# A change to a kernel

A Trainium2 kernel in Tile for eight cores. Each change is traced through the code before it is run; then its result is given, and at the end why.

## The inputs

From the reference program:

~~~python
kernel_name = 'mk_xattn_ffn_d1_seqx_r4_a1f975'
~~~

The reference program's inputs, by name, type and shape, before any split over the cores:

~~~text
x: bfloat16 [4, 512, 512]
ctx_1024: bfloat16 [4, 512, 256]
L0_xattn_Wq: bfloat16 [512, 512]
L0_xattn_bq: bfloat16 [512]
L0_xattn_Wk: bfloat16 [256, 512]
L0_xattn_bk: bfloat16 [512]
L0_xattn_Wv: bfloat16 [256, 512]
L0_xattn_bv: bfloat16 [512]
L0_xattn_Wkv_dca: bfloat16 [256, 1024]
L0_xattn_bkv_dca: bfloat16 [1024]
L0_xattn_qn_w: bfloat16 [32]
L0_xattn_qn_b: bfloat16 [32]
L0_xattn_kn_w: bfloat16 [32]
L0_xattn_kn_b: bfloat16 [32]
L0_xattn_kn_dca_w: bfloat16 [32]
L0_xattn_kn_dca_b: bfloat16 [32]
L0_xattn_Wo: bfloat16 [512, 512]
L0_xattn_bo: bfloat16 [512]
L0_ffn_gate_w: bfloat16 [64, 512]
L0_ffn_w_gate: bfloat16 [64, 352, 512]
L0_ffn_w_up: bfloat16 [64, 352, 512]
L0_ffn_w_down: bfloat16 [64, 512, 352]
L0_ffn_sh_gate: bfloat16 [704, 512]
L0_ffn_sh_up: bfloat16 [704, 512]
L0_ffn_sh_down: bfloat16 [512, 704]
~~~

## The kernel

This version passes the check below. Parts that the changes do not touch are left out, as marked.

~~~python
from contextlib import ExitStack
import concourse.bass as bass
from concourse import mybir
from concourse.masks import make_identity
BF = mybir.dt.bfloat16
F32 = mybir.dt.float32
I32 = mybir.dt.int32
ALU = mybir.AluOpType
ACTF = mybir.ActivationFunctionType
AX = mybir.AxisListType
RG = [list(range(8))]
CORES = ("core_a", "core_b", "hbm")
D, H, HD, NK, NDCA = 512, 16, 32, 496, 16
NE, F, CAP, FS = 8, 352, 384, 704
NT = 16
FT = [(0, 128), (128, 128), (256, 96)]
ST = [(i * 128, min(128, FS - i * 128)) for i in range(6)]
DUMMY = 2048
def input_shard_spec():
    return {
        "x": (("core_a", "core_b"), "hbm", None),
        "ctx_1024": (("core_a", "core_b"), None, None),
        "L0_ffn_w_gate": (CORES, None, None),
        "L0_ffn_w_up": (CORES, None, None),
        "L0_ffn_w_down": (CORES, None, None),
    }
def kernel(tc, ins, outs):
    nc = tc.nc
    out = outs[0]
    V, S, G, PE = nc.vector, nc.scalar, nc.gpsimd, nc.tensor
    A = {k.replace("L0_xattn_", "").replace("L0_ffn_", ""): v for k, v in ins.items()}
    ydram = nc.dram_tensor("ydram", [2048 + CAP, D], BF, kind="Internal")
    xall = nc.dram_tensor("xall", [2048, D], BF, kind="Internal")
    with ExitStack() as es:
        cst = es.enter_context(tc.sbuf_pool(name="cst", bufs=1))
        wts = es.enter_context(tc.sbuf_pool(name="wts", bufs=1))
        ptr = es.enter_context(tc.psum_pool(name="ptr", bufs=2))
        S.preload_act_table_set("natural_log_exp_and_others")
        pid = V.partition_id()
        p1 = es.enter_context(ExitStack())
        stg = p1.enter_context(tc.sbuf_pool(name="stg", bufs=4))
        at = p1.enter_context(tc.sbuf_pool(name="at", bufs=1))
        tmp = p1.enter_context(tc.sbuf_pool(name="tmp", bufs=2))
        pb = p1.enter_context(tc.psum_pool(name="pb", bufs=2))
        cb = at.tile([128, 4, 256], BF, name="cb")
        nc.sync.dma_start(out=cb[:], in_=A["ctx_1024"][0, :, :].rearrange("(a p) d -> p a d", p=128))
        xb = at.tile([128, 2, D], BF, name="xb")
        nc.sync.dma_start(out=xb[:], in_=A["x"][0, :, :].rearrange("(a p) d -> p a d", p=128))
        wkv = at.tile([128, 2, 2, D], BF, name="wkv")
        nc.scalar.dma_start(out=wkv[:, :, 0, :], in_=A["Wk"][:, :].rearrange("(a p) d -> p a d", p=128))
        nc.scalar.dma_start(out=wkv[:, :, 1, :], in_=A["Wv"][:, :].rearrange("(a p) d -> p a d", p=128))
        wq = at.tile([128, 4, D], BF, name="wq")
        nc.sync.dma_start(out=wq[:], in_=A["Wq"][:, :].rearrange("(a p) d -> p a d", p=128))
        aff0 = at.tile([6, 32], BF, name="aff0")
        for i, nm in enumerate(("qn_w", "qn_b", "kn_w", "kn_b", "kn_dca_w", "kn_dca_b")):
            nc.scalar.dma_start(out=aff0[i:i + 1, :], in_=A[nm][:].unsqueeze(0))
        wdc = at.tile([128, 2, 1024], BF, name="wdc")
        nc.scalar.dma_start(out=wdc[:], in_=A["Wkv_dca"][:, :].rearrange("(a p) d -> p a d", p=128))
        ident = cst.tile([128, 128], BF, name="ident")
        make_identity(nc, ident[:])
        brow = at.tile([1, 3072], BF, name="brow")
        for nm, o, n in (("bk", 512, 512), ("bv", 1024, 512), ("bq", 0, 512), ("bkv_dca", 1536, 1024), ("bo", 2560, 512)):
            nc.gpsimd.dma_start(out=brow[:, o:o + n], in_=A[nm][:].unsqueeze(0))
        ones = cst.tile([128, 128], BF, name="ones")
        V.memset(ones[:], 1.0)
        onesr = at.tile([1, 512], BF, name="onesr")
        V.memset(onesr[:], 1.0)
        epsc = cst.tile([128, 2], F32, name="epsc")
        V.memset(epsc[:, 0:1], 1e-5)
        V.memset(epsc[:, 1:2], 1e-6)
        hmn = at.tile([128, 128], BF, name="hmn")
        V.memset(hmn[:], 0.0)
        for r in range(4):
            V.memset(hmn[32 * r:32 * r + 32, 32 * r:32 * r + 32], 1.0 / HD)
        selj = cst.tile([16, 8, 16], BF, name="selj")
        G.memset(selj[:], 1.0)
        G.affine_select(out=selj[:], in_=selj[:], compare_op=ALU.is_equal, fill=0.0, base=0, pattern=[[0, 8], [1, 16]], channel_multiplier=-1)
        bmask = cst.tile([128, 8, 32], BF, name="bmask")
        G.memset(bmask[:], 1.0)
        G.affine_select(out=bmask[:], in_=bmask[:], compare_op=ALU.is_ge, fill=0.0, base=0, pattern=[[-16, 8], [0, 32]], channel_multiplier=1)
        G.affine_select(out=bmask[:], in_=bmask[:], compare_op=ALU.is_ge, fill=0.0, base=15, pattern=[[16, 8], [0, 32]], channel_multiplier=-1)
        dve_only = [False]
        def evac(o, i, k):
            if dve_only[0] or k % 3 < 2:
                V.tensor_copy(o, i)
            else:
                S.copy(o, i)
        cnt = [0]
        def next_evac(o, i):
            evac(o, i, cnt[0])
            cnt[0] += 1
        wgT = wts.tile([128, 4, NE * F], BF, name="wgT")
        wuT = wts.tile([128, 4, NE * F], BF, name="wuT")
        wdT = wts.tile([128, NE, 3, D], BF, name="wdT")
        shT = wts.tile([128, 2, 4, FS], BF, name="shT")
        sdT = wts.tile([128, 6, D], BF, name="sdT")
        def weight_units():
            for i, nm in enumerate(("sh_gate", "sh_up")):
                t = stg.tile([128, 6, D], BF, name="sg")
                nc.sync.dma_start(out=t[:, 0:5, :], in_=A[nm][0:640, :].rearrange("(a p) d -> p a d", p=128))
                nc.sync.dma_start(out=t[:64, 5, :], in_=A[nm][640:704, :])
                for f2 in range(3):
                    n = 256 if f2 < 2 else 192
                    ps = ptr.tile([128, 4, 256], BF, name="tr")
# ... lines 105 to 111 left out
            t = stg.tile([128, 4, FS], BF, name="sg")
            nc.sync.dma_start(out=t[:], in_=A["sh_down"][:, :].rearrange("(a p) f -> p a f", p=128))
            for f2 in range(3):
                ps = ptr.tile([128, 2, 512], BF, name="tr")
# ... lines 116 to 127 left out
            for c in range(4):
                t0, t1 = (0, 6, 12, 18, 22)[c], (0, 6, 12, 18, 22)[c + 1]
                for nm, dst in (("w_gate", wgT), ("w_up", wuT)):
                    t = stg.tile([128, 6, D], BF, name="sg")
                    src = A[nm][:, :, :].flatten_outer_dims()
                    nc.sync.dma_start(out=t[:, 0:t1 - t0, :], in_=src[t0 * 128:t1 * 128, :].rearrange("(a p) d -> p a d", p=128))
                    for tp in range(t0, t1, 2):
                        ps = ptr.tile([128, 4, 256], BF, name="tr")
# ... lines 136 to 140 left out
                t = stg.tile([128, 2, 4, F], BF, name="sg")
                src = A["w_down"][:, :, :].flatten_outer_dims()
                nc.sync.dma_start(out=t[:].rearrange("p e a f -> p (e a) f"), in_=src[c * 1024:(c + 1) * 1024, :].rearrange("(a p) f -> p a f", p=128))
                for e2 in range(2):
                    e = c * 2 + e2
                    ps = ptr.tile([128, 2, 512], BF, name="tr")
# ... lines 147 to 151 left out
                ps = ptr.tile([128, 2, 512], BF, name="tr")
# ... lines 153 to 157 left out
        units = weight_units()
        def pump(n=1):
            for _ in range(n):
                if next(units, "end") == "end":
                    return
        def row_norm(dst, src, eps, f32dst=None):
            st = tmp.tile([128, 2, 6], F32, name="st")
            mv = tmp.tile([128, 2, 2], F32, name="mv")
            for a in range(2):
                V.bn_stats(st[:, a, :], src[:, a, :])
                V.bn_aggr(mv[:, a, :], st[:, a, :])
            rs = tmp.tile([128, 2], F32, name="rs")
            ve = tmp.tile([128, 2], F32, name="ve")
            S.activation(ve[:], mv[:, :, 1], ACTF.Ln, bias=epsc[:, 0:1])
            S.activation(rs[:], ve[:], ACTF.Exp, scale=-0.5)
            for a in range(2):
                V.tensor_scalar(dst[:, a, :], src[:, a, :], mv[:, a, 0:1], rs[:, a:a + 1], ALU.subtract, ALU.mult)
        def transpose_rows(dst, src, k0=0):
            ps = ptr.tile([128, 4, 256], BF, name="tr")
            for a in range(2):
                for k in range(4):
                    PE.transpose(ps[:, k, a * 128:(a + 1) * 128], src[:, a, k * 128:(k + 1) * 128], ident[:])
            evac(dst[:], ps[:], k0)
        def centre(dst, src, groups, eng):
            sm = tmp.tile([src.shape[0], groups], F32, name="csm")
            mn = tmp.tile([src.shape[0], groups], F32, name="cmn")
            V.reduce_sum(sm[:], src, AX.X)
            V.tensor_scalar_mul(mn[:], sm[:], 1.0 / HD)
            m = mn[:]
            if len(src.shape) == 4:
                m = m.rearrange("p (a h) -> p a h", a=src.shape[1]).unsqueeze(3)
            else:
                m = m.unsqueeze(2)
            eng.tensor_tensor(dst, src, m.to_broadcast(list(src.shape)), ALU.subtract)
        cT = at.tile([128, 2, 512], BF, name="cT")
        psc = ptr.tile([128, 2, 512], BF, name="tr")
        for a in range(4):
            for k in range(2):
                PE.transpose(psc[:, k, a * 128:(a + 1) * 128], cb[:, a, k * 128:(k + 1) * 128], ident[:])
        V.tensor_copy(cT[:], psc[:])
        wkv5 = wkv[:].rearrange("p a f (h t d) -> p a (f h) t d", t=2, d=HD)
        wk3 = wkv[:].rearrange("p a f (h t d) -> p (a f h) t d", t=2, d=HD)[:, :, 0, :]
        wkc = at.tile([128, 2, H, HD], BF, name="wkc")
        centre(wkc[:].rearrange("p a h d -> p (a h) d"), wk3, 32, V)
        bkv5 = brow[:, 512:1536].rearrange("o (h t d) -> o h t d", t=2, d=HD)
        bkc = at.tile([1, H, HD], BF, name="bkc")
        centre(bkc[:], bkv5[:, :, 0, :], 16, V)
        xa = at.tile([128, 2, D], BF, name="xa")
        row_norm(xa, xb, 1e-5)
        xaT = at.tile([128, 4, 256], BF, name="xaT")
        transpose_rows(xaT, xa)
        wqc = wq
        centre(wqc[:].rearrange("p a (h d) -> p (a h) d", d=HD), wq[:].rearrange("p a (h d) -> p (a h) d", d=HD), 64, G)
        bqc = brow[:, 0:512].rearrange("o (h d) -> o h d", d=HD)
        centre(bqc, bqc, 16, V)
        aff4 = at.tile([6, 4, 32], BF, name="aff4")
        V.tensor_copy(aff4[:], aff0[:].unsqueeze(1).to_broadcast([6, 4, 32]))
        psa = ptr.tile([128, 6], BF, name="tr")
        PE.transpose(psa[:], aff4[:].rearrange("p a b -> p (a b)"), ident[:6, :6])
        aff = at.tile([128, 6], F32, name="aff")
        V.tensor_copy(aff[:], psa[:])
        sc = float(HD) ** -0.5
        V.tensor_scalar_mul(aff[:, 0:2], aff[:, 0:2], sc)
        vsb = at.tile([128, 4, H, HD + 1], BF, name="vsb")
        G.memset(vsb[:, :, :, HD:HD + 1], 1.0)
        kT = at.tile([128, 4, 512], BF, name="kT")
        G.memset(kT[:, :, NK:512], 0.0)
        qT = at.tile([128, 4, 256], BF, name="qT")
        def head_norm(dst, ps, pv, n, ac):
            sq = tmp.tile([128, 512], BF, name="hsq")
            S.square(sq[:, :n], ps)
            PE.matmul(pv, hmn[:], sq[:, :n], start=True, stop=True)
            rs = tmp.tile([128, 512], F32, name="hrs")
            S.activation(rs[:, :n], pv, ACTF.Ln, bias=epsc[:, 1:2])
            S.activation(rs[:, :n], rs[:, :n], ACTF.Exp, scale=-0.5)
            kn = tmp.tile([128, 512], BF, name="hkn")
            V.scalar_tensor_tensor(kn[:, :n], ps, aff[:, ac:ac + 1], rs[:, :n], ALU.mult, ALU.mult)
            return kn
        for b in range(4):
            ps = pb.tile([128, 2, 512], F32, name="big")
            for k in range(2):
                PE.matmul(ps[:, 0, :], wkc[:, k, 4 * b:4 * b + 4, :], cT[:, k, :], start=(k == 0), stop=False)
            PE.matmul(ps[:, 0, :], bkc[:, 4 * b:4 * b + 4, :], onesr[:], start=False, stop=True)
            kn = head_norm(None, ps[:, 0, :], ps[:, 1, :], 512, 2)
            V.tensor_scalar(kT[:, b, 0:NK], kn[:, 0:NK], aff[:, 3:4], None, ALU.add)
            pump(1)
        for b2 in range(2):
            ps = pb.tile([128, 2, 512], F32, name="big")
            for j in range(2):
                b = b2 * 2 + j
                o = ps[:, 0, j * 256:(j + 1) * 256]
                for k in range(4):
                    PE.matmul(o, wqc[:, k, b * 128:(b + 1) * 128], xaT[:, k, :], start=(k == 0), stop=False)
                PE.matmul(o, bqc[:, 4 * b:4 * b + 4, :], onesr[:, :256], start=False, stop=True)
            qn = head_norm(None, ps[:, 0, :], ps[:, 1, :], 512, 0)
            V.tensor_scalar(qT[:, 2 * b2:2 * b2 + 2, :], qn[:].rearrange("p (b t) -> p b t", b=2), aff[:, 1:2], None, ALU.add)
            pump(1)
        for kt in range(4):
            np_ = 128 if kt < 3 else NK - 384
            ps = pb.tile([128, 512], F32, name="sm")
            for k in range(2):
                PE.matmul(ps[:np_, :], cT[:, k, kt * 128:kt * 128 + np_], wkv5[:, k, :, 1, :], start=(k == 0), stop=False)
            PE.matmul(ps[:np_, :], ones[0:1, :np_], bkv5[:, :, 1, :], start=False, stop=True)
            S.copy(vsb[:np_, kt, :, 0:HD], ps[:np_, :].rearrange("p (h d) -> p h d", d=HD))
            pump(1)
        sqk = at.tile([128, 4, 512], BF, name="sqk")
        sqq = at.tile([128, 4, 256], BF, name="sqq")
        G.tensor_tensor(sqk[:], kT[:], kT[:], ALU.mult)
        G.tensor_tensor(sqq[:], qT[:], qT[:], ALU.mult)
        pn = pb.tile([128, 96], F32, name="sm")
        hs4 = hmn[:].rearrange("p (r d) -> p r d", d=HD)[:, :, 0]
        for b in range(4):
            for a in range(2):
                PE.matmul(pn[:, (a * 4 + b) * 4:(a * 4 + b) * 4 + 4], sqq[:, b, a * 128:(a + 1) * 128], hs4, start=True, stop=True)
            for kt in range(4):
                PE.matmul(pn[:, 32 + (kt * 4 + b) * 4:36 + (kt * 4 + b) * 4], sqk[:, b, kt * 128:(kt + 1) * 128], hs4, start=True, stop=True)
        mx = tmp.tile([128, 2], BF, name="mx")
        V.reduce_max(mx[:, 0:1], pn[:, 0:32], AX.X)
        V.reduce_max(mx[:, 1:2], pn[:, 32:96], AX.X)
        pmx = ptr.tile([1, 2, 128], BF, name="tr")
        for i in range(2):
            PE.transpose(pmx[:, i, :], mx[:, i:i + 1], ident[:])
        m2 = tmp.tile([1, 2], F32, name="m2")
        V.reduce_max(m2[:], pmx[:], AX.X)
        flag = at.tile([1, 1], I32, name="flag")
        V.tensor_scalar(flag[:], m2[:, 0:1], m2[:, 1:2], 70.0 * 70.0 / 1024.0, ALU.mult, ALU.is_gt)
        wdk = wdc[:, :, 0:512].rearrange("p a (h d) -> p a h d", d=HD)
        centre(wdk, wdk, 32, G)
        wdcc = wdc
        bdc = brow[:, 1536:2048].rearrange("o (h d) -> o h d", d=HD)
        centre(bdc, bdc, 16, V)
        psd = pb.tile([128, 2, 512], F32, name="big")
        for b in range(4):
            for k in range(2):
                PE.matmul(psd[:, 0, b * 16:(b + 1) * 16], wdcc[:, k, b * 128:(b + 1) * 128], cT[:, k, NK:512], start=(k == 0), stop=False)
            PE.matmul(psd[:, 0, b * 16:(b + 1) * 16], bdc[:, 4 * b:4 * b + 4, :], onesr[:, :16], start=False, stop=True)
        kdn = head_norm(None, psd[:, 0, :64], psd[:, 1, :64], 64, 4)
        bdk = at.tile([128, 4, 4, 16], BF, name="bdk")
        G.memset(bdk[:], 0.0)
        for r in range(4):
            V.tensor_scalar(bdk[32 * r:32 * r + 32, :, r, :], kdn[32 * r:32 * r + 32, :64].rearrange("p (b j) -> p b j", j=16), aff[32 * r:32 * r + 32, 5:6], None, ALU.add)
        psv0 = pb.tile([16, 512], F32, name="sm")
        for k in range(2):
            PE.matmul(psv0[:], cT[:, k, NK:512], wdc[:, k, 512:1024], start=(k == 0), stop=False)
        PE.matmul(psv0[:], ones[0:1, :16], brow[:, 2048:2560], start=False, stop=True)
        vd = at.tile([16, 512], BF, name="vd")
        S.copy(vd[:], psv0[:])
        bdv = at.tile([128, 2, 8, HD], BF, name="bdv")
        psv = pb.tile([128, 2, 256], F32, name="sm")
        for hf in range(2):
            PE.matmul(psv[:, hf, :], selj[:].rearrange("j h k -> j (h k)"), vd[:, hf * 256:(hf + 1) * 256], start=True, stop=True)
        for hf in range(2):
            V.tensor_tensor(bdv[:, hf, :, :], psv[:, hf, :].rearrange("p (h d) -> p h d", d=HD), bmask[:], ALU.mult)
        pss = pb.tile([128, 2, 256], F32, name="sm")
        for a in range(2):
            for b in range(4):
                PE.matmul(pss[:, a, b * 64:(b + 1) * 64], qT[:, b, a * 128:(a + 1) * 128], bdk[:, b, :, :], start=True, stop=True)
        sd3 = pss[:].rearrange("p a (h j) -> p (a h) j", j=16)
        md = tmp.tile([128, 32], F32, name="md")
        V.reduce_max(md[:], sd3, AX.X)
        sd = tmp.tile([128, 32, 16], F32, name="hrs")
        V.tensor_tensor(sd[:], sd3, md[:].unsqueeze(2).to_broadcast([128, 32, 16]), ALU.subtract)
        ed = tmp.tile([128, 32, 16], F32, name="hrs")
        S.activation(ed[:], sd[:], ACTF.Exp)
        zd = tmp.tile([128, 32], F32, name="zd")
        V.reduce_sum(zd[:], ed[:], AX.X)
        rd = tmp.tile([128, 32], F32, name="rd")
        V.reciprocal(rd[:], zd[:])
        pd = tmp.tile([128, 32, 16], BF, name="hkn")
        V.tensor_tensor(pd[:], ed[:], rd[:].unsqueeze(2).to_broadcast([128, 32, 16]), ALU.mult)
        pst = ptr.tile([128, 4, 128], BF, name="tr")
        pdT = at.tile([128, 4, 128], BF, name="pdT")
        for g in range(4):
            PE.transpose(pst[:, g, :], pd[:, g * 8:(g + 1) * 8, :], ident[:])
        V.tensor_copy(pdT[:], pst[:])
        cxd = at.tile([128, 2, 512], F32, name="cxd")
        psx = pb.tile([128, 2, 512], F32, name="big")
        for a in range(2):
            for hf in range(2):
                PE.matmul(psx[:, a, hf * 256:(hf + 1) * 256], pdT[:, a * 2 + hf, :], bdv[:, hf, :, :], start=True, stop=True)
        S.copy(cxd[:], psx[:])
        utri = cst.tile([128, 128], BF, name="utri")
        G.memset(utri[:], 1.0)
        G.affine_select(out=utri[:], in_=utri[:], compare_op=ALU.is_gt, fill=0.0, base=0, pattern=[[1, 128]], channel_multiplier=-1)
        iot = cst.tile([128, 128], BF, name="iot")
        G.iota(iot[:], pattern=[[1, 128]], base=0, channel_multiplier=0, allow_small_or_imprecise_dtypes=True)
        pcol = cst.tile([128, 1], F32, name="pcol")
        G.iota(pcol[:], pattern=[[0, 1]], base=0, channel_multiplier=1, allow_small_or_imprecise_dtypes=True)
        tcon = cst.tile([128, NT, NE, 3], BF, name="tcon")
        G.iota(tcon[:].rearrange("p t e j -> p t (e j)"), pattern=[[1, NT], [0, NE * 3]], base=1, channel_multiplier=0, allow_small_or_imprecise_dtypes=True)
        dumo = cst.tile([128, 3], F32, name="dumo")
        G.iota(dumo[:], pattern=[[128, 3]], base=DUMMY + 128, channel_multiplier=1, allow_small_or_imprecise_dtypes=True)
        zero = cst.tile([128, 1, D], BF, name="zero")
        G.memset(zero[:], 0.0)
        wo = at.tile([128, 4, D], BF, name="wo")
        nc.sync.dma_start(out=wo[:], in_=A["Wo"][:, :].rearrange("(a p) d -> p a d", p=128))
        gw = at.tile([64, D], BF, name="gw")
        nc.sync.dma_start(out=gw[:], in_=A["gate_w"][:, :])
        ctx = at.tile([128, 2, D], BF, name="wkc")
        dve_only[0] = True
        def pv_head(po, ptl, h):
            for a in range(2):
                for kt in range(4):
                    np_ = 128 if kt < 3 else NK - 384
                    PE.matmul(po[a][:, h % 8, :], ptl[:np_, kt, a * 128:(a + 1) * 128], vsb[:np_, kt, h, :], start=(kt == 0), stop=(kt == 3))
        def finish(po, hh):
            for a in range(2):
                rz = tmp.tile([128, 8], F32, name="rz")
                V.reciprocal(rz[:], po[a][:, :, HD])
                cm = tmp.tile([128, 8, HD], F32, name="cm")
                V.tensor_tensor(cm[:], po[a][:, :, 0:HD], rz[:].unsqueeze(2).to_broadcast([128, 8, HD]), ALU.mult)
                V.tensor_tensor(ctx[:, a, hh * 256:(hh + 1) * 256], cm[:].rearrange("p h d -> p (h d)"), cxd[:, a, hh * 256:(hh + 1) * 256], ALU.add)
        prev = None
        po = None
        for h in range(H):
            ps = pb.tile([128, 4, 256], F32, name="big")
            r = 32 * (h % 4)
            for kt in range(4):
                PE.matmul(ps[:, kt, :], kT[r:r + 32, h // 4, kt * 128:(kt + 1) * 128], qT[r:r + 32, h // 4, :], start=True, stop=True)
            ptl = tmp.tile([128, 4, 256], BF, name="ptl")
            S.activation(ptl[:], ps[:], ACTF.Exp)
            pump(1 + h % 2)
            if prev is not None:
                if prev[1] % 8 == 0:
                    po = [pb.tile([128, 8, HD + 1], F32, name="sm") for _ in range(2)]
# ... lines 383 to 386 left out
        pv_head(po, *prev)
        finish(po, 1)
        dve_only[0] = False
        unsafe = nc.values_load(flag[0:1, 0:1], min_val=0, max_val=1)
        with tc.If(unsafe != 0):
            sel = at.tile([128, 4, 128], BF, name="sel")
            nm = at.tile([128, 2, H], F32, name="nm")
            for a in range(2):
                for hp in range(8):
                    ps = pb.tile([128, 2, 512], F32, name="big")
                    for i in range(2):
                        h = hp * 2 + i
                        r = 32 * (h % 4)
                        PE.matmul(ps[:, i, 0:NK], qT[r:r + 32, h // 4, a * 128:(a + 1) * 128], kT[r:r + 32, h // 4, 0:NK], start=True, stop=True)
                    V.tensor_reduce(nm[:, a, hp * 2:hp * 2 + 2], ps[:, :, 0:NK], AX.X, ALU.max, negate=True)
            nmb = at.tile([128, 2, 4, 32], BF, name="nmb")
            G.memset(nmb[:, :, :, H:32], 0.0)
            for a in range(2):
                V.tensor_copy(nmb[:, a, :, 0:H], nm[:, a, :].unsqueeze(1).to_broadcast([128, 4, H]))
            pst = ptr.tile([128, 256], BF, name="tr")
            for a in range(2):
                PE.transpose(pst[:, a * 128:(a + 1) * 128], nmb[:, a, :, :], ident[:])
            nmT = at.tile([128, 256], BF, name="nmT")
            V.tensor_copy(nmT[:], pst[:])
            for h in range(H):
                if h % 8 == 0:
                    po = [pb.tile([128, 8, HD + 1], F32, name="sm") for _ in range(2)]
                r = 32 * (h % 4)
                if h % 4 == 0:
                    for r2 in range(4):
                        V.tensor_copy(sel[32 * r2:32 * r2 + 32, r2, :], ident[32 * r2:32 * r2 + 32, 32 * r2 + h + r2:32 * r2 + h + r2 + 1].to_broadcast([32, 128]))
                ps = pb.tile([128, 4, 256], F32, name="big")
                for kt in range(4):
                    PE.matmul(ps[:, kt, :], kT[r:r + 32, h // 4, kt * 128:(kt + 1) * 128], qT[r:r + 32, h // 4, :], start=True, stop=False)
                    PE.matmul(ps[:, kt, :], sel[r:r + 32, h % 4, :], nmT[r:r + 32, :], start=False, stop=True)
                ptl = tmp.tile([128, 4, 256], BF, name="ptl")
                S.activation(ptl[:], ps[:], ACTF.Exp)
                pv_head(po, ptl, h)
                if h % 8 == 7:
                    finish(po, h // 8)
        cxT = at.tile([128, 4, 256], BF, name="xaT")
        transpose_rows(cxT, ctx)
        x1 = wts.tile([128, 2, D], F32, name="x1")
        for a in range(2):
            ps = pb.tile([128, 512], F32, name="sm")
            for k in range(4):
                PE.matmul(ps[:], cxT[:, k, a * 128:(a + 1) * 128], wo[:, k, :], start=(k == 0), stop=False)
            PE.matmul(ps[:], ones[0:1, :], brow[:, 2560:3072], start=False, stop=True)
            V.tensor_tensor(x1[:, a, :], ps[:], xb[:, a, :], ALU.add)
        xn = at.tile([128, 2, D], F32, name="wdc")
        row_norm(xn, x1, 1e-5)
        xh = wts.tile([128, 2, D], BF, name="xh")
        V.tensor_copy(xh[:], xn[:])
        xl = at.tile([128, 2, D], BF, name="cb")
        V.tensor_tensor(xl[:], xn[:], xh[:], ALU.subtract)
        xhT = wts.tile([128, 4, 256], BF, name="xhT")
        transpose_rows(xhT, xh)
        xlT = at.tile([128, 4, 256], BF, name="xa")
        transpose_rows(xlT, xl, 3)
        gT = at.tile([128, 4, 64], BF, name="gT")
        pst = ptr.tile([128, 4, 64], BF, name="tr")
        for k in range(4):
            PE.transpose(pst[:, k, :], gw[:, k * 128:(k + 1) * 128], ident[:64, :64])
        V.tensor_copy(gT[:], pst[:])
        w2 = wts.tile([128, 2, 64], BF, name="w2")
        for a in range(2):
            ps = pb.tile([128, 64], F32, name="sm")
# ... lines 454 to 456 left out
            lg = tmp.tile([128, 64], F32, name="lg")
            V.tensor_copy(lg[:], ps[:])
            m8 = tmp.tile([128, 8], F32, name="m8")
            V.max(m8[:], lg[:])
            nmx = tmp.tile([128, 1], F32, name="nmx")
            V.tensor_scalar_mul(nmx[:], m8[:, 0:1], -1.0)
            e = tmp.tile([128, 64], F32, name="e")
            zz = tmp.tile([128, 1], F32, name="zz")
            S.activation(e[:], lg[:], ACTF.Exp, bias=nmx[:], accum_out=zz[:])
            V.tensor_scalar_max(e[:], e[:], 1e-30)
            em = tmp.tile([128, 64], F32, name="em")
            s6 = tmp.tile([128, 1], F32, name="s6")
            V.scalar_tensor_tensor(em[:], lg[:], m8[:, 5:6], e[:], ALU.is_ge, ALU.mult, accum_out=s6[:])
            dn = tmp.tile([128, 1], F32, name="dn")
            V.scalar_tensor_tensor(dn[:], zz[:], 1e-20, s6[:], ALU.mult, ALU.add)
            rn = tmp.tile([128, 1], F32, name="rn")
            V.reciprocal(rn[:], dn[:])
            V.tensor_scalar_mul(w2[:, a, :], em[:], rn[:])
        wall = wts.tile([128, 8, 2, 64], BF, name="wall")
# ... lines 476 to 490 left out
        wc = ls.tile([128, NT, NE], BF, name="wc")
        V.tensor_copy(wc[:], wall[:].rearrange("p r a f -> p (r a) f")[:, :, bass.ds(pid * 8, 8)])
        mk = ls.tile([128, NT, NE], BF, name="mk")
        V.tensor_scalar(mk[:], wc[:], 0.0, None, ALU.is_gt)
        pp = pf.tile([128, NT, NE], F32, name="o")
# ... lines 496 to 499 left out
        pos = ls.tile([128, NT, NE], F32, name="pos")
        V.tensor_copy(pos[:], pp[:])
        vm = ls.tile([128, NT, NE], BF, name="vm")
        V.scalar_tensor_tensor(vm[:], pos[:], float(CAP), mk[:], ALU.is_lt, ALU.mult)
        j1 = ls.tile([128, NT, NE], F32, name="j1")
        V.tensor_scalar(j1[:], pos[:], 128.0, None, ALU.is_ge)
        jf = ls.tile([128, NT, NE], F32, name="jf")
        V.scalar_tensor_tensor(jf[:], pos[:], 256.0, j1[:], ALU.is_ge, ALU.add)
        pm = ls.tile([128, NT, NE], F32, name="pm")
        V.scalar_tensor_tensor(pm[:], jf[:], -128.0, pos[:], ALU.mult, ALU.add)
        V.scalar_tensor_tensor(pm[:], pm[:], 1.0, vm[:], ALU.add, ALU.mult)
        pmd = ls.tile([128, NT, NE, 2], BF, name="pmd")
        V.tensor_scalar(pmd[:], pm[:].unsqueeze(3).to_broadcast([128, NT, NE, 2]), 1.0, None, ALU.subtract)
        R = ls.tile([128, NT, NE, 3, 3], BF, name="R")
        bj = ls.tile([128, NT, NE, 3], BF, name="bj")
# ... lines 515 to 519 left out
        base = ls.tile([128, 2, D], F32, name="base")
        hs = ls.tile([128, 6, 256], BF, name="hs")
        for f in range(6):
            f0, fn = ST[f]
            pg = pf.tile([128, CAP], F32, name="g")
            pu = pf.tile([128, CAP], F32, name="u")
# ... lines 526 to 529 left out
            sg = lt.tile([128, CAP], BF, name="sgl")
            S.activation(sg[:fn, :256], pg[:fn, :256], ACTF.Silu)
            V.tensor_tensor(hs[:fn, f, :], pu[:fn, :256], sg[:fn, :256], ALU.mult)
        for a in range(2):
            po_ = pf.tile([128, 512], F32, name="o")
# ... lines 535 to 539 left out
        def make_list(e):
            oh = lt.tile([128, NT, 64, 2], BF, name="oh")
            V.tensor_tensor(oh[:], iot[:].rearrange("p (s b) -> p s b", b=2).unsqueeze(1).to_broadcast([128, NT, 64, 2]),
                            pmd[:, :, e, :].unsqueeze(2).to_broadcast([128, NT, 64, 2]), ALU.is_equal)
            pl = pf.tile([128, 9], F32, name="o")
            for t in range(NT):
                PE.matmul(pl[:], oh[:, t, :, :], R[:, t, e, :, :], start=(t == 0), stop=(t == NT - 1))
            L = ls.tile([128, 3, 3], F32, name=f"L{e}")
            V.tensor_copy(L[:].rearrange("p a b -> p (a b)"), pl[:])
            idf = lt.tile([128, 3], F32, name="idf")
            V.scalar_tensor_tensor(idf[:], L[:, 1, :], 128.0, L[:, 0, :], ALU.mult, ALU.add)
            gi = lt.tile([128, 3], I32, name="gi")
            V.tensor_scalar(gi[:], idf[:], 128.0, 0.0, ALU.subtract, ALU.max)
            emp = lt.tile([128, 3], F32, name="emp")
            V.scalar_tensor_tensor(emp[:], L[:, 1, :], 0.0, dumo[:], ALU.is_equal, ALU.mult)
            si = ls.tile([128, 3], I32, name=f"si{e}")
            V.scalar_tensor_tensor(si[:], idf[:], -128.0, emp[:], ALU.add, ALU.add)
            xg = lg_.tile([128, 3, D], BF, name="xg")
# ... lines 558 to 561 left out
        def make_xT(e):
            L, si, xg = lst[e]
            xgT = lt.tile([128, 4, CAP], BF, name="xgT")
            ps = ptr.tile([128, 4, 256], BF, name="tr")
# ... lines 566 to 569 left out
            ps = ptr.tile([128, 4, 128], BF, name="tr")
# ... lines 571 to 574 left out
        def gate_up(e):
            xgT = xts[e]
            hT = lt.tile([128, 3, CAP], BF, name="hT")
            for m, (f0, fn) in enumerate(FT):
                pg = pf.tile([128, CAP], F32, name="g")
                pu = pf.tile([128, CAP], F32, name="u")
# ... lines 581 to 585 left out
                sg = lt.tile([128, CAP], BF, name="sgl")
# ... lines 587 to 589 left out
        def down(e, hT):
            L, si, xg = lst[e]
            eo = lt.tile([128, 3, D], BF, name="eo")
            grp = f"sc{e}"
            for j in range(3):
                po_ = pf.tile([128, 512], F32, name="o")
                for m, (f0, fn) in enumerate(FT):
                    PE.matmul(po_[:], hT[:fn, m, j * 128:(j + 1) * 128], wdT[:fn, e, m, :], start=(m == 0), stop=(m == 2))
                S.activation(eo[:, j, :], po_[:], ACTF.Copy, scale=L[:, 2, j:j + 1])
                i = G.indirect_dma_start(out=ydram[:], out_offset=bass.IndirectOffsetOnAxis(ap=si[:, j:j + 1], axis=0), in_=eo[:, j, :], in_offset=None, compute_op=ALU.add)
                tc.declare_no_dep(i.ins, group=grp, reason="rows of one expert are distinct") if j else None
                tc.add_to_no_dep_group(grp, i.ins)
# ... lines 602 to 615 left out
        y8 = ls.tile([128, 8, 2, D], BF, name="y8")
# ... lines 617 to 620 left out
        fin = ls.tile([128, 2, D], BF, name="fin")
        for a in range(2):
            po_ = pf.tile([128, 512], F32, name="o")
# ... lines 624 to 626 left out
        fall = ls.tile([128, 8, 2, D], BF, name="fall")
# ... lines 628 to 633 left out
~~~

## The check

Each version is built for the chip and then run in the instruction-level simulator with its race detector on. The run must end, and the outputs must be finite and agree with the reference within bounds. A version can fail by a data race, a semaphore race, a deadlock, NaN or inf, wrong values, a read of memory that it has not written, or a refusal by the build. The simulator fills memory that was never written with NaN and refuses most reads of bytes that still belong to an earlier tile. Tile gives a tile its slot at its first write; tiles of one tag take their slots in the order in which the code first writes them, while other ready work may be reordered; a deadlock over slots is found when the kernel is built.

## Change 1, to the kernel above

~~~diff
--- before.py
+++ after.py
@@ -42,25 +42,29 @@
         at = p1.enter_context(tc.sbuf_pool(name="at", bufs=1))
         tmp = p1.enter_context(tc.sbuf_pool(name="tmp", bufs=2))
         pb = p1.enter_context(tc.psum_pool(name="pb", bufs=2))
+        brow = at.tile([1, 3072], BF, name="brow")
+        def load_bias(eng, nm, o, n):
+            eng.dma_start(out=brow[:, o:o + n], in_=A[nm][:].unsqueeze(0))
         cb = at.tile([128, 4, 256], BF, name="cb")
+        load_bias(nc.sync, "bk", 512, 512)
+        load_bias(nc.sync, "bv", 1024, 512)
         nc.sync.dma_start(out=cb[:], in_=A["ctx_1024"][0, :, :].rearrange("(a p) d -> p a d", p=128))
         xb = at.tile([128, 2, D], BF, name="xb")
         nc.sync.dma_start(out=xb[:], in_=A["x"][0, :, :].rearrange("(a p) d -> p a d", p=128))
         wkv = at.tile([128, 2, 2, D], BF, name="wkv")
         nc.scalar.dma_start(out=wkv[:, :, 0, :], in_=A["Wk"][:, :].rearrange("(a p) d -> p a d", p=128))
         nc.scalar.dma_start(out=wkv[:, :, 1, :], in_=A["Wv"][:, :].rearrange("(a p) d -> p a d", p=128))
+        load_bias(nc.scalar, "bq", 0, 512)
         wq = at.tile([128, 4, D], BF, name="wq")
         nc.sync.dma_start(out=wq[:], in_=A["Wq"][:, :].rearrange("(a p) d -> p a d", p=128))
         aff0 = at.tile([6, 32], BF, name="aff0")
         for i, nm in enumerate(("qn_w", "qn_b", "kn_w", "kn_b", "kn_dca_w", "kn_dca_b")):
             nc.scalar.dma_start(out=aff0[i:i + 1, :], in_=A[nm][:].unsqueeze(0))
+        load_bias(nc.scalar, "bkv_dca", 1536, 1024)
         wdc = at.tile([128, 2, 1024], BF, name="wdc")
         nc.scalar.dma_start(out=wdc[:], in_=A["Wkv_dca"][:, :].rearrange("(a p) d -> p a d", p=128))
         ident = cst.tile([128, 128], BF, name="ident")
         make_identity(nc, ident[:])
-        brow = at.tile([1, 3072], BF, name="brow")
-        for nm, o, n in (("bk", 512, 512), ("bv", 1024, 512), ("bq", 0, 512), ("bkv_dca", 1536, 1024), ("bo", 2560, 512)):
-            nc.gpsimd.dma_start(out=brow[:, o:o + n], in_=A[nm][:].unsqueeze(0))
         ones = cst.tile([128, 128], BF, name="ones")
         V.memset(ones[:], 1.0)
         onesr = at.tile([1, 512], BF, name="onesr")
@@ -222,7 +226,8 @@
         G.memset(vsb[:, :, :, HD:HD + 1], 1.0)
         kT = at.tile([128, 4, 512], BF, name="kT")
         G.memset(kT[:, :, NK:512], 0.0)
-        qT = at.tile([128, 4, 256], BF, name="qT")
+        qm = at.tile([128, 4, 4, 256], BF, name="qm")
+        G.memset(qm[:], 0.0)
         def head_norm(dst, ps, pv, n, ac):
             sq = tmp.tile([128, 512], BF, name="hsq")
             S.square(sq[:, :n], ps)
@@ -250,7 +255,9 @@
                     PE.matmul(o, wqc[:, k, b * 128:(b + 1) * 128], xaT[:, k, :], start=(k == 0), stop=False)
                 PE.matmul(o, bqc[:, 4 * b:4 * b + 4, :], onesr[:, :256], start=False, stop=True)
             qn = head_norm(None, ps[:, 0, :], ps[:, 1, :], 512, 0)
-            V.tensor_scalar(qT[:, 2 * b2:2 * b2 + 2, :], qn[:].rearrange("p (b t) -> p b t", b=2), aff[:, 1:2], None, ALU.add)
+            for r in range(4):
+                rr = slice(32 * r, 32 * r + 32)
+                V.tensor_scalar(qm[rr, 2 * b2:2 * b2 + 2, r, :], qn[rr, :].rearrange("p (b t) -> p b t", b=2), aff[rr, 1:2], None, ALU.add)
             pump(1)
         for kt in range(4):
             np_ = 128 if kt < 3 else NK - 384
@@ -260,82 +267,106 @@
             PE.matmul(ps[:np_, :], ones[0:1, :np_], bkv5[:, :, 1, :], start=False, stop=True)
             S.copy(vsb[:np_, kt, :, 0:HD], ps[:np_, :].rearrange("p (h d) -> p h d", d=HD))
             pump(1)
-        sqk = at.tile([128, 4, 512], BF, name="sqk")
-        sqq = at.tile([128, 4, 256], BF, name="sqq")
-        G.tensor_tensor(sqk[:], kT[:], kT[:], ALU.mult)
-        G.tensor_tensor(sqq[:], qT[:], qT[:], ALU.mult)
-        pn = pb.tile([128, 96], F32, name="sm")
-        hs4 = hmn[:].rearrange("p (r d) -> p r d", d=HD)[:, :, 0]
-        for b in range(4):
-            for a in range(2):
-                PE.matmul(pn[:, (a * 4 + b) * 4:(a * 4 + b) * 4 + 4], sqq[:, b, a * 128:(a + 1) * 128], hs4, start=True, stop=True)
-            for kt in range(4):
-                PE.matmul(pn[:, 32 + (kt * 4 + b) * 4:36 + (kt * 4 + b) * 4], sqk[:, b, kt * 128:(kt + 1) * 128], hs4, start=True, stop=True)
-        mx = tmp.tile([128, 2], BF, name="mx")
-        V.reduce_max(mx[:, 0:1], pn[:, 0:32], AX.X)
-        V.reduce_max(mx[:, 1:2], pn[:, 32:96], AX.X)
-        pmx = ptr.tile([1, 2, 128], BF, name="tr")
-        for i in range(2):
-            PE.transpose(pmx[:, i, :], mx[:, i:i + 1], ident[:])
-        m2 = tmp.tile([1, 2], F32, name="m2")
-        V.reduce_max(m2[:], pmx[:], AX.X)
         flag = at.tile([1, 1], I32, name="flag")
-        V.tensor_scalar(flag[:], m2[:, 0:1], m2[:, 1:2], 70.0 * 70.0 / 1024.0, ALU.mult, ALU.is_gt)
-        wdk = wdc[:, :, 0:512].rearrange("p a (h d) -> p a h d", d=HD)
-        centre(wdk, wdk, 32, G)
-        wdcc = wdc
-        bdc = brow[:, 1536:2048].rearrange("o (h d) -> o h d", d=HD)
-        centre(bdc, bdc, 16, V)
-        psd = pb.tile([128, 2, 512], F32, name="big")
-        for b in range(4):
+        cxd = at.tile([128, 2, 512], F32, name="cxd")
+        def side_work():
+            wdk = wdc[:, :, 0:512].rearrange("p a (h d) -> p a h d", d=HD)
+            centre(wdk, wdk, 32, G)
+            wdcc = wdc
+            bdc = brow[:, 1536:2048].rearrange("o (h d) -> o h d", d=HD)
+            centre(bdc, bdc, 16, V)
+            yield
+            psd = pb.tile([128, 2, 512], F32, name="big")
+            for b in range(4):
+                for k in range(2):
+                    PE.matmul(psd[:, 0, b * 16:(b + 1) * 16], wdcc[:, k, b * 128:(b + 1) * 128], cT[:, k, NK:512], start=(k == 0), stop=False)
+                PE.matmul(psd[:, 0, b * 16:(b + 1) * 16], bdc[:, 4 * b:4 * b + 4, :], onesr[:, :16], start=False, stop=True)
+            psv0 = ptr.tile([16, 512], F32, name="tr")
             for k in range(2):
-                PE.matmul(psd[:, 0, b * 16:(b + 1) * 16], wdcc[:, k, b * 128:(b + 1) * 128], cT[:, k, NK:512], start=(k == 0), stop=False)
-            PE.matmul(psd[:, 0, b * 16:(b + 1) * 16], bdc[:, 4 * b:4 * b + 4, :], onesr[:, :16], start=False, stop=True)
-        kdn = head_norm(None, psd[:, 0, :64], psd[:, 1, :64], 64, 4)
-        bdk = at.tile([128, 4, 4, 16], BF, name="bdk")
-        G.memset(bdk[:], 0.0)
-        for r in range(4):
-            V.tensor_scalar(bdk[32 * r:32 * r + 32, :, r, :], kdn[32 * r:32 * r + 32, :64].rearrange("p (b j) -> p b j", j=16), aff[32 * r:32 * r + 32, 5:6], None, ALU.add)
-        psv0 = pb.tile([16, 512], F32, name="sm")
-        for k in range(2):
-            PE.matmul(psv0[:], cT[:, k, NK:512], wdc[:, k, 512:1024], start=(k == 0), stop=False)
-        PE.matmul(psv0[:], ones[0:1, :16], brow[:, 2048:2560], start=False, stop=True)
-        vd = at.tile([16, 512], BF, name="vd")
-        S.copy(vd[:], psv0[:])
-        bdv = at.tile([128, 2, 8, HD], BF, name="bdv")
-        psv = pb.tile([128, 2, 256], F32, name="sm")
-        for hf in range(2):
-            PE.matmul(psv[:, hf, :], selj[:].rearrange("j h k -> j (h k)"), vd[:, hf * 256:(hf + 1) * 256], start=True, stop=True)
-        for hf in range(2):
-            V.tensor_tensor(bdv[:, hf, :, :], psv[:, hf, :].rearrange("p (h d) -> p h d", d=HD), bmask[:], ALU.mult)
-        pss = pb.tile([128, 2, 256], F32, name="sm")
-        for a in range(2):
+                PE.matmul(psv0[:], cT[:, k, NK:512], wdc[:, k, 512:1024], start=(k == 0), stop=False)
+            PE.matmul(psv0[:], ones[0:1, :16], brow[:, 2048:2560], start=False, stop=True)
+            vd = at.tile([16, 512], BF, name="vd")
+            V.tensor_copy(vd[:], psv0[:])
+            sqd = tmp.tile([128, 64], BF, name="sqd")
+            S.square(sqd[:], psd[:, 0, :64])
+            yield
+            PE.matmul(psd[:, 1, :64], hmn[:], sqd[:], start=True, stop=True)
+            rsd = tmp.tile([128, 64], F32, name="rsd")
+            S.activation(rsd[:], psd[:, 1, :64], ACTF.Ln, bias=epsc[:, 1:2])
+            S.activation(rsd[:], rsd[:], ACTF.Exp, scale=-0.5)
+            kdn = tmp.tile([128, 64], BF, name="kdn")
+            V.scalar_tensor_tensor(kdn[:], psd[:, 0, :64], aff[:, 4:5], rsd[:], ALU.mult, ALU.mult)
+            bdk = at.tile([128, 4, 4, 16], BF, name="bdk")
+            G.memset(bdk[:], 0.0)
+            for r in range(4):
+                V.tensor_scalar(bdk[32 * r:32 * r + 32, :, r, :], kdn[32 * r:32 * r + 32, :64].rearrange("p (b j) -> p b j", j=16), aff[32 * r:32 * r + 32, 5:6], None, ALU.add)
+            bdv = at.tile([128, 2, 8, HD], BF, name="bdv")
+            psv = ptr.tile([128, 2, 256], F32, name="tr")
+            for hf in range(2):
+                PE.matmul(psv[:, hf, :], selj[:].rearrange("j h k -> j (h k)"), vd[:, hf * 256:(hf + 1) * 256], start=True, stop=True)
+            for hf in range(2):
+                V.tensor_tensor(bdv[:, hf, :, :], psv[:, hf, :].rearrange("p (h d) -> p h d", d=HD), bmask[:], ALU.mult)
+            yield
+            pss = ptr.tile([128, 2, 256], F32, name="tr")
+            for a in range(2):
+                for b in range(4):
+                    for r in range(4):
+                        PE.matmul(pss[:, a, b * 64 + r * 16:b * 64 + (r + 1) * 16], qm[:, b, r, a * 128:(a + 1) * 128], bdk[:, b, r, :], start=True, stop=True)
+            sd3 = pss[:].rearrange("p a (h j) -> p (a h) j", j=16)
+            yield
+            md = tmp.tile([128, 32], F32, name="md")
+            V.reduce_max(md[:], sd3, AX.X)
+            sd = tmp.tile([128, 32, 16], F32, name="hrs")
+            V.tensor_tensor(sd[:], sd3, md[:].unsqueeze(2).to_broadcast([128, 32, 16]), ALU.subtract)
+            ed = tmp.tile([128, 32, 16], F32, name="hrs")
+            S.activation(ed[:], sd[:], ACTF.Exp)
+            zd = tmp.tile([128, 32], F32, name="zd")
+            V.reduce_sum(zd[:], ed[:], AX.X)
+            rd = tmp.tile([128, 32], F32, name="rd")
+            V.reciprocal(rd[:], zd[:])
+            pd = tmp.tile([128, 32, 16], BF, name="hkn")
+            V.tensor_tensor(pd[:], ed[:], rd[:].unsqueeze(2).to_broadcast([128, 32, 16]), ALU.mult)
+            yield
+            pst = ptr.tile([128, 4, 128], BF, name="tr")
+            pdT = at.tile([128, 4, 128], BF, name="pdT")
+            for g in range(4):
+                PE.transpose(pst[:, g, :], pd[:, g * 8:(g + 1) * 8, :], ident[:])
+            V.tensor_copy(pdT[:], pst[:])
+            yield
+            psx = pb.tile([128, 2, 512], F32, name="big")
+            for a in range(2):
+                for hf in range(2):
+                    PE.matmul(psx[:, a, hf * 256:(hf + 1) * 256], pdT[:, a * 2 + hf, :], bdv[:, hf, :, :], start=True, stop=True)
+            V.tensor_copy(cxd[:], psx[:])
+            yield
+            sqk = at.tile([128, 4, 512], BF, name="wq")
+            sqq = at.tile([128, 4, 256], BF, name="cb")
+            G.tensor_tensor(sqk[:], kT[:], kT[:], ALU.mult)
+            for r in range(4):
+                rr = slice(32 * r, 32 * r + 32)
+                G.tensor_tensor(sqq[rr], qm[rr, :, r, :], qm[rr, :, r, :], ALU.mult)
+            yield
+            pn = ptr.tile([128, 96], F32, name="tr")
+            hs4 = hmn[:].rearrange("p (r d) -> p r d", d=HD)[:, :, 0]
             for b in range(4):
-                PE.matmul(pss[:, a, b * 64:(b + 1) * 64], qT[:, b, a * 128:(a + 1) * 128], bdk[:, b, :, :], start=True, stop=True)
-        sd3 = pss[:].rearrange("p a (h j) -> p (a h) j", j=16)
-        md = tmp.tile([128, 32], F32, name="md")
-        V.reduce_max(md[:], sd3, AX.X)
-        sd = tmp.tile([128, 32, 16], F32, name="hrs")
-        V.tensor_tensor(sd[:], sd3, md[:].unsqueeze(2).to_broadcast([128, 32, 16]), ALU.subtract)
-        ed = tmp.tile([128, 32, 16], F32, name="hrs")
-        S.activation(ed[:], sd[:], ACTF.Exp)
-        zd = tmp.tile([128, 32], F32, name="zd")
-        V.reduce_sum(zd[:], ed[:], AX.X)
-        rd = tmp.tile([128, 32], F32, name="rd")
-        V.reciprocal(rd[:], zd[:])
-        pd = tmp.tile([128, 32, 16], BF, name="hkn")
-        V.tensor_tensor(pd[:], ed[:], rd[:].unsqueeze(2).to_broadcast([128, 32, 16]), ALU.mult)
-        pst = ptr.tile([128, 4, 128], BF, name="tr")
-        pdT = at.tile([128, 4, 128], BF, name="pdT")
-        for g in range(4):
-            PE.transpose(pst[:, g, :], pd[:, g * 8:(g + 1) * 8, :], ident[:])
-        V.tensor_copy(pdT[:], pst[:])
-        cxd = at.tile([128, 2, 512], F32, name="cxd")
-        psx = pb.tile([128, 2, 512], F32, name="big")
-        for a in range(2):
-            for hf in range(2):
-                PE.matmul(psx[:, a, hf * 256:(hf + 1) * 256], pdT[:, a * 2 + hf, :], bdv[:, hf, :, :], start=True, stop=True)
-        S.copy(cxd[:], psx[:])
+                for a in range(2):
+                    PE.matmul(pn[:, (a * 4 + b) * 4:(a * 4 + b) * 4 + 4], sqq[:, b, a * 128:(a + 1) * 128], hs4, start=True, stop=True)
+                for kt in range(4):
+                    PE.matmul(pn[:, 32 + (kt * 4 + b) * 4:36 + (kt * 4 + b) * 4], sqk[:, b, kt * 128:(kt + 1) * 128], hs4, start=True, stop=True)
+            yield
+            mx = tmp.tile([128, 2], BF, name="mx")
+            V.reduce_max(mx[:, 0:1], pn[:, 0:32], AX.X)
+            V.reduce_max(mx[:, 1:2], pn[:, 32:96], AX.X)
+            yield
+            pmx = ptr.tile([1, 2, 128], BF, name="tr")
+            for i in range(2):
+                PE.transpose(pmx[:, i, :], mx[:, i:i + 1], ident[:])
+            yield
+            m2 = tmp.tile([1, 2], F32, name="m2")
+            V.reduce_max(m2[:], pmx[:], AX.X)
+            V.tensor_scalar(flag[:], m2[:, 0:1], m2[:, 1:2], 70.0 * 70.0 / 1024.0, ALU.mult, ALU.is_gt)
+            yield
+        side = side_work()
         utri = cst.tile([128, 128], BF, name="utri")
         G.memset(utri[:], 1.0)
         G.affine_select(out=utri[:], in_=utri[:], compare_op=ALU.is_gt, fill=0.0, base=0, pattern=[[1, 128]], channel_multiplier=-1)
@@ -351,6 +382,7 @@
         G.memset(zero[:], 0.0)
         wo = at.tile([128, 4, D], BF, name="wo")
         nc.sync.dma_start(out=wo[:], in_=A["Wo"][:, :].rearrange("(a p) d -> p a d", p=128))
+        load_bias(nc.sync, "bo", 2560, 512)
         gw = at.tile([64, D], BF, name="gw")
         nc.sync.dma_start(out=gw[:], in_=A["gate_w"][:, :])
         ctx = at.tile([128, 2, D], BF, name="wkc")
@@ -371,11 +403,11 @@
         po = None
         for h in range(H):
             ps = pb.tile([128, 4, 256], F32, name="big")
-            r = 32 * (h % 4)
             for kt in range(4):
-                PE.matmul(ps[:, kt, :], kT[r:r + 32, h // 4, kt * 128:(kt + 1) * 128], qT[r:r + 32, h // 4, :], start=True, stop=True)
+                PE.matmul(ps[:, kt, :], kT[:, h // 4, kt * 128:(kt + 1) * 128], qm[:, h // 4, h % 4, :], start=True, stop=True)
             ptl = tmp.tile([128, 4, 256], BF, name="ptl")
             S.activation(ptl[:], ps[:], ACTF.Exp)
+            next(side, None)
             pump(1 + h % 2)
             if prev is not None:
                 if prev[1] % 8 == 0:
@@ -384,41 +416,35 @@
                 if prev[1] % 8 == 7:
                     finish(po, prev[1] // 8)
             prev = (ptl, h)
+        for _ in side:
+            pass
         pv_head(po, *prev)
         finish(po, 1)
         dve_only[0] = False
         unsafe = nc.values_load(flag[0:1, 0:1], min_val=0, max_val=1)
         with tc.If(unsafe != 0):
-            sel = at.tile([128, 4, 128], BF, name="sel")
-            nm = at.tile([128, 2, H], F32, name="nm")
+            nm = at.tile([128, 2, H], BF, name="nm")
             for a in range(2):
                 for hp in range(8):
                     ps = pb.tile([128, 2, 512], F32, name="big")
                     for i in range(2):
                         h = hp * 2 + i
-                        r = 32 * (h % 4)
-                        PE.matmul(ps[:, i, 0:NK], qT[r:r + 32, h // 4, a * 128:(a + 1) * 128], kT[r:r + 32, h // 4, 0:NK], start=True, stop=True)
+                        PE.matmul(ps[:, i, 0:NK], qm[:, h // 4, h % 4, a * 128:(a + 1) * 128], kT[:, h // 4, 0:NK], start=True, stop=True)
                     V.tensor_reduce(nm[:, a, hp * 2:hp * 2 + 2], ps[:, :, 0:NK], AX.X, ALU.max, negate=True)
-            nmb = at.tile([128, 2, 4, 32], BF, name="nmb")
-            G.memset(nmb[:, :, :, H:32], 0.0)
-            for a in range(2):
-                V.tensor_copy(nmb[:, a, :, 0:H], nm[:, a, :].unsqueeze(1).to_broadcast([128, 4, H]))
-            pst = ptr.tile([128, 256], BF, name="tr")
-            for a in range(2):
-                PE.transpose(pst[:, a * 128:(a + 1) * 128], nmb[:, a, :, :], ident[:])
-            nmT = at.tile([128, 256], BF, name="nmT")
+            pst = ptr.tile([16, 256], BF, name="tr")
+            for a in range(2):
+                PE.transpose(pst[:, a * 128:(a + 1) * 128], nm[:, a, :], ident[:])
+            nmT = at.tile([16, 256], BF, name="nmT")
             V.tensor_copy(nmT[:], pst[:])
+            sel = at.tile([16, 16, 128], BF, name="xa")
+            V.tensor_copy(sel[:], ident[0:16, 0:16].unsqueeze(2).to_broadcast([16, 16, 128]))
             for h in range(H):
                 if h % 8 == 0:
                     po = [pb.tile([128, 8, HD + 1], F32, name="sm") for _ in range(2)]
-                r = 32 * (h % 4)
-                if h % 4 == 0:
-                    for r2 in range(4):
-                        V.tensor_copy(sel[32 * r2:32 * r2 + 32, r2, :], ident[32 * r2:32 * r2 + 32, 32 * r2 + h + r2:32 * r2 + h + r2 + 1].to_broadcast([32, 128]))
                 ps = pb.tile([128, 4, 256], F32, name="big")
                 for kt in range(4):
-                    PE.matmul(ps[:, kt, :], kT[r:r + 32, h // 4, kt * 128:(kt + 1) * 128], qT[r:r + 32, h // 4, :], start=True, stop=False)
-                    PE.matmul(ps[:, kt, :], sel[r:r + 32, h % 4, :], nmT[r:r + 32, :], start=False, stop=True)
+                    PE.matmul(ps[:, kt, :], kT[:, h // 4, kt * 128:(kt + 1) * 128], qm[:, h // 4, h % 4, :], start=True, stop=False)
+                    PE.matmul(ps[:, kt, :], sel[:, h, :], nmT[:], start=False, stop=True)
                 ptl = tmp.tile([128, 4, 256], BF, name="ptl")
                 S.activation(ptl[:], ps[:], ACTF.Exp)
                 pv_head(po, ptl, h)
~~~

### Trace

1. The diff, hunk by hunk.
- Biases: `brow` is created first; `load_bias` fills slices 512:1024, 1024:1536, 0:512, 1536:2560 from the sync and scalar queues instead of gpsimd.
- `qT` becomes `qm` [128,4,4,256], zeroed by `G.memset(qm[:], 0.0)`; the q write becomes four 32-row writes.
- The norm check and the DCA branch move into generator `side_work`. PSUM tag `sm` becomes `tr` for `psv0`, `psv`, `pss`, `pn`; `sqk`/`sqq` take tags `wq`/`cb`; new `tmp` tags are `sqd`, `rsd`, `kdn`.
- `bo` is loaded after `wo`.
- The head loop uses K=128 matmuls and calls `next(side, None)`; `for _ in side` drains it.
- The `If` body: `nm` in BF, `nmT` [16,256], `sel` [16,16,128] under tag `xa`.

2. Does every read of `brow` have a writer? bk is 512:1024, bv 1024:1536, bq 0:512, bkv_dca 1536:2560, bo 2560:3072, which cover all 3072 columns without overlap. The first reader, `centre(bkc[:], bkv5...)`, reads 512:1536, after those loads in the code. `bo` is read only at `brow[:, 2560:3072]` in the x1 loop, after its load. Tile makes the semaphores. These are plain uncast copies into SBUF; the Trainium skill's DMA page gives simple loads to HWDGE (SP or ACT) and reserves casts and accumulates for GpSimd. No bias load casts, since the declared destination is BF and plain loads of other inputs already go through these queues.

3. Does `qm` hold the right bytes? For b2=0, r=0: rows 0:32, blocks 0:2, slot 0, from `qn[rr, :]` viewed [32,2,256], with scalar `aff[rr, 1:2]`. Shapes agree and all operands start in the same quadrant. For b2=1, r=3: rows 96:128, blocks 2:4, slot 3. The other rows of each slot keep the memset zero. The memset precedes the writes and overlaps them, so Tile orders it. Thus `qm[:, b, r, :]` is head 4b+r on rows 32r to 32r+31 and zero elsewhere.

4. Do the K=128 scores match? h=0: `kT[:, 0, ...]` against `qm[:, 0, 0, :]`; rows 32:128 contribute finite k times 0. h=7 uses `qm[:, 1, 3, :]`, h=15 uses `qm[:, 3, 3, :]`. kT columns 0:496 come from the four b trips and 496:512 from its memset, so no NaN meets a zero. Output [128,256] F32 is 1 KiB, two groups per bank, opened and finished in turn. Closed.

5. DCA scores: `pss[:, a, b*64+r*16 : ...+16]` takes `qm[:, b, r, tokens]` against `bdk[:, b, r, :]`, nonzero on the same 32 rows. Column b*64+r*16+j is head 4b+r, index j, the layout that `(h j)` expects. `pss` is 2×256×4 = 2048 bytes, one bank. Each start clears bits but not data, per the skill's PSUM page, and each 16-column group is a single matmul, so the others survive.

6. Does the side work finish in time? The yields are: centre 1, psd 2, bdk/bdv 3, pss 4, softmax 5, pdT 6, cxd 7, squares 8, pn 9, mx 10, pmx 11, flag 12. The call at head h runs part h+1. `cxd` is written at h=6; the first `finish(po, prev[1] // 8)` needs prev 7, so it runs at h=8. Program order has the write first. `flag` is written at h=11; `values_load` follows the loop. `vd` and `sqd` are made in part 2 and read in part 3. Closed.

7. Can slots of `big` lock? First writes run ps0, ps1, psd, ps2, ps3. Two slots: psd takes ps0's after Exp(0), ps2 takes ps1's after Exp(1). psd's later matmul into bank 1 needs only `sqd` and `hmn`, no further big slot; then `kdn` releases psd. ps3 takes whichever of ps2 and psd frees first. `psx` in part 7 is evacuated in its own part. No cycle.

8. Can `tr` lock? `pss` stays live from h=3 to part 5 at h=4, while `pump(2)` at h=3 wants tr tiles. Slots come from a free pool, so pump tiles pass through the other slot one after another as they are evacuated. If a later pump tile had to wait for `pss`, the softmax reads of `pss` depend on no pump tile and can be scheduled. `pn` (h=8 to 9) and `pmx` (h=10 to 11) are the same shape. Lines 105 to 157 are partly left out, so yields inside a unit are unseen; even one tile held over a yield leaves a second slot for the side tile. No cycle appears in what is printed.

9. PSUM total: `tr` maximum 2 KiB ×2 = 2 banks, `big` 4 KiB ×2 = 4, `sm` 2. Eight banks, the full memory and unchanged. `psv0` [16,512] F32 is exactly one bank. PSUM readers are V and S only; the G operands (`wdk`, `kT`, `qm`, `bdk`) are in SBUF.

10. Do the retagged tiles meet live data? `sqk` is 4096 bytes as `wq` is, and wq's last readers are the q matmuls. `sqq` is 2048 bytes as `cb` is; cb's last readers are the first transposes, and `xl` follows later. `sqq[rr]` and `qm[rr, :, r, :]` are both [32,4,256]; four r trips fill all 128 rows before pn reads them. `hrs` holds sd and ed in two slots, and no third is needed until both are done. Closed.

11. wts: 22528×2+24576+11264+6144+4096+2048+2048+256+2048 = 97536. stg: 4×6144 = 24576. at: 65856, with qm 8192 and xa now 4096 (`sel` 16×128×2). tmp: 9792×2 = 19584, with the three new tags (128+256+128, doubled: 1024). cst: 3680. Sum 211232, against about 208 KiB. The growth is 1024 + 2048 − 1024 − 512 − 64 + (6144 − 6144) = 1472, so about 1,600 remain. Lines 476 to 490 are left out, but `ls` and `pf` evidently open there after the first phase. It fits on the printed tiles, narrowly.

12. The `If` body. `nm` BF was F32 then copied to BF `nmb`, so the rounding is equal; a max reduction into BF already occurs with `mx`. Transposing `nm[:, a, :]` [128,16] gives [16,128], both halves filling `pst` [16,256]. `sel[p,h,m] = ident[p,h]`, so `sel[:, h, :]` with `nmT` puts row h, minus the maximum, on all 128 outputs. K=16 for both operands at partition 0. The second matmul adds under start=False directly after its own group's start. `xa` was last read by `transpose_rows(xaT, xa)`; `xlT` takes the tag after the block. Closed.

13. Leftover names: `r` is gone from the head loops and no printed line there uses it; lines 383 to 386 are left out and lie between `po` creation and `finish`, where `pv_head` takes no `r`. `qT`, `nmb` and `psd` have no other printed reader.

14. Weighing: no fault followed from any step. The riskiest new access is `pss`/`psd` held across a yield under two-slot tags; it is closed by independent readers (`V.reduce_max(md[:], sd3, AX.X)`, the `kdn` line). Next is SBUF, about 1,600 bytes clear. The forecast is a pass, with a slot deadlock or lack of space as the remaining risks.

Verdict before the run: it passes the check (chance of passing: 82 in 100).

### Result

The version passed the check.

## Why change 1 passed

A near version deadlocked:

~~~text
concourse.bass_interp.DeadlockException: Deadlock detected!
Tile sm_586 (needed by I-587, InstMatmult from kernel.py::306) is waiting for a slot of tag 'sm' (without tag= or offset=, a tile's tag is its name) of pool 'pb' (bufs=2); all of that tag's slots are held by sm_556, sm_557.
Tile sg_1012 (needed by I-1013, InstDMACopy from kernel.py::137) is waiting for a slot of tag 'sg' (without tag= or offset=, a tile's tag is its name) of pool 'stg' (bufs=4); all of that tag's slots are held by sg_698, sg_773, sg_867, sg_947.
If the tiles on a line above must be live at the same time, raise bufs= for their tag or give some of them another tag.
[cut]
~~~

From that version to this one:

~~~diff
--- before.py
+++ after.py
@@ -282,5 +282,5 @@
                     PE.matmul(psd[:, 0, b * 16:(b + 1) * 16], wdcc[:, k, b * 128:(b + 1) * 128], cT[:, k, NK:512], start=(k == 0), stop=False)
                 PE.matmul(psd[:, 0, b * 16:(b + 1) * 16], bdc[:, 4 * b:4 * b + 4, :], onesr[:, :16], start=False, stop=True)
-            psv0 = pb.tile([16, 512], F32, name="sm")
+            psv0 = ptr.tile([16, 512], F32, name="tr")
             for k in range(2):
                 PE.matmul(psv0[:], cT[:, k, NK:512], wdc[:, k, 512:1024], start=(k == 0), stop=False)
@@ -302,5 +302,5 @@
                 V.tensor_scalar(bdk[32 * r:32 * r + 32, :, r, :], kdn[32 * r:32 * r + 32, :64].rearrange("p (b j) -> p b j", j=16), aff[32 * r:32 * r + 32, 5:6], None, ALU.add)
             bdv = at.tile([128, 2, 8, HD], BF, name="bdv")
-            psv = pb.tile([128, 2, 256], F32, name="sm")
+            psv = ptr.tile([128, 2, 256], F32, name="tr")
             for hf in range(2):
                 PE.matmul(psv[:, hf, :], selj[:].rearrange("j h k -> j (h k)"), vd[:, hf * 256:(hf + 1) * 256], start=True, stop=True)
@@ -308,5 +308,5 @@
                 V.tensor_tensor(bdv[:, hf, :, :], psv[:, hf, :].rearrange("p (h d) -> p h d", d=HD), bmask[:], ALU.mult)
             yield
-            pss = pb.tile([128, 2, 256], F32, name="sm")
+            pss = ptr.tile([128, 2, 256], F32, name="tr")
             for a in range(2):
                 for b in range(4):
@@ -347,5 +347,5 @@
                 G.tensor_tensor(sqq[rr], qm[rr, :, r, :], qm[rr, :, r, :], ALU.mult)
             yield
-            pn = pb.tile([128, 96], F32, name="sm")
+            pn = ptr.tile([128, 96], F32, name="tr")
             hs4 = hmn[:].rearrange("p (r d) -> p r d", d=HD)[:, :, 0]
             for b in range(4):
~~~

The change moves the DCA branch into the head loop, where `po = [pb.tile([128, 8, HD + 1], F32, name="sm") for _ in range(2)]` takes both `sm` slots at h=1. They are freed only by `finish(po, 0)` at h=8, and `finish` also reads `cxd`.

`cxd` comes from `psx`, which needs `bdv` (from `psv`) and `pdT` (from `pss`). Both PSUM tiles are first written while `po` is held: `psv` at h=2 and `pss` at h=3. Under tag `sm`, each would wait for `finish`, while `finish` waits for the `ps` of h=7, which the order of tag `big` places behind `psx`. The lines that prevent this are `psv = ptr.tile([128, 2, 256], F32, name="tr")` and the same tag on `pss`.

The near version shows the cycle. `sm_586` waits for a slot held by `sm_556` and `sm_557`. Counting from the hunk header, `kernel.py::306` is the `psv` matmul; the two holders are the `po` pair. The message does not name the variables, but tiles and instructions share one running number (`sm_586` and `I-587`), so `sm_556` and `sm_557` were created with no instruction between them, and before `psv` only the `po` list does that under `sm`. The count agrees: the eight `pv_head` matmuls at h=1, then the tiles and instructions of h=2 up to `bdv`, take 558 to 585, and `psv` is 586. The waiting `sg_1012` is likely a consequence.

The deciding rule, that a tile waits while all its tag's slots are held, comes from the message. In the kernel before the change, the same tiles stood under `sm` safely, because the whole branch ran before the first `po`.

The trace in hindsight. Step 6 decided the ordering: the calls place `cxd` at h=6 and the first `finish` at h=8. Steps 7 and 8 closed `big` and `tr`. No step said that `po` holds both `sm` slots from h=1 to h=8, so the reason for moving `psv` and `pss` to `tr` went untraced; step 14 ranked `pss`/`psd` across a yield as the riskiest instead.

Recounted, step 11's sums hold: 211232 bytes, about 1,600 spare, growth 1472. Steps 8 and 11 rested partly on left-out lines: the yields inside `weight_units`, and where `ls` and `pf` open. The pass settles both doubts for the simulator; a chip was not run.

To carry over. When work is interleaved into a loop that holds every slot of a tag across many trips, check whether the holder's release needs a result of that work or comes behind it in the order of another tag, and if so give the work's tiles another tag, raise `bufs=` for their tag, or run that work before the holder's first write.
